# A change to a kernel

A Trainium2 kernel in raw Bass. Each change is traced through the code before it is run; then its result is given, and at the end why.

## The inputs

From the reference program:

~~~python
kernel_name = 'mk_flamingo_gated_d4_seqx_r8_39d388'
~~~

The reference program's inputs, by name, type and shape:

~~~text
x: float32 [32, 64, 128]
ctx_768: float32 [32, 64, 96]
g_xattn: float32 [4]
g_ffn: float32 [4]
L0_xattn_Wq: float32 [128, 128]
L0_xattn_bq: float32 [128]
L0_xattn_Wk: float32 [96, 128]
L0_xattn_bk: float32 [128]
L0_xattn_Wv: float32 [96, 128]
L0_xattn_bv: float32 [128]
L0_ffn_w_gate: float32 [512, 128]
L0_ffn_w_up: float32 [512, 128]
L0_ffn_w_down: float32 [128, 512]
L1_xattn_ln1_g: float32 [128]
L1_xattn_ln1_b: float32 [128]
L1_xattn_ln2_g: float32 [96]
L1_xattn_ln2_b: float32 [96]
L1_xattn_Wq: float32 [128, 128]
L1_xattn_bq: float32 [128]
L1_xattn_Wk: float32 [96, 128]
L1_xattn_bk: float32 [128]
L1_xattn_Wv: float32 [96, 128]
L1_xattn_bv: float32 [128]
L1_xattn_Wo: float32 [128, 128]
L1_xattn_bo: float32 [128]
L1_ffn_gate_w: float32 [16, 128]
L1_ffn_w1: float32 [16, 128, 128]
L1_ffn_w2: float32 [16, 128, 128]
L1_ffn_shared_gu: float32 [256, 128]
L1_ffn_shared_down: float32 [128, 128]
L2_xattn_Wq: float32 [128, 128]
L2_xattn_Wk: float32 [96, 128]
L2_xattn_Wv: float32 [96, 128]
L2_xattn_Wo: float32 [128, 128]
L2_xattn_bo: float32 [128]
L2_ffn_w_gate: float32 [128, 8]
L2_ffn_w1: float32 [8, 128, 256]
L2_ffn_w3: float32 [8, 128, 256]
L2_ffn_w2: float32 [8, 256, 128]
L3_xattn_w_q: float32 [128, 128]
L3_xattn_b_q: float32 [128]
L3_xattn_w_k: float32 [96, 128]
L3_xattn_b_k: float32 [128]
L3_xattn_w_v: float32 [96, 128]
L3_xattn_b_v: float32 [128]
L3_xattn_w_o: float32 [128, 128]
L3_xattn_b_o: float32 [128]
L3_ffn_Wg: float32 [8, 128]
L3_ffn_W1: float32 [8, 352, 128]
L3_ffn_W2: float32 [8, 352, 128]
L3_ffn_W3: float32 [8, 128, 352]
~~~

## The kernel

This version passes the check below. Parts that the changes do not touch are left out, as marked.

~~~python
from contextlib import ExitStack
import numpy as np
import concourse.bass as bass
from concourse import mybir
F32 = mybir.dt.float32
BF16 = mybir.dt.bfloat16
F32R = mybir.dt.float32r
U32 = mybir.dt.uint32
I32 = mybir.dt.int32
ALU = mybir.AluOpType
ACT = mybir.ActivationFunctionType
AX = mybir.AxisListType
P = 128
SEQS, LEN, DIM = 32, 64, 128
CTX = 96
TILES = SEQS * LEN // P
# ... lines 17 to 24 left out
C_IDENT, C_HEAD, C_VALUE, C_SEQ, C_IOTA, C_ABOVE, C_ROW, C_SPILL, C_END = 0, 128, 132, 260, 388, 428, 556, 572, 595
EXPERTS, HALF, HBLOCKS = 8, 8, 23
# ... lines 27 to 59 left out
def build(nc, a, out):
    with ExitStack() as ctx:
        def sb(name, shape, dt=F32):
            return ctx.enter_context(nc.sbuf_tensor(name, shape, dt))
        def sem(name):
            return ctx.enter_context(nc.semaphore(name))
        x = sb("x", [P, TILES, DIM])
        const = sb("const", [P, C_END])
        ident = const[:, C_IDENT:C_HEAD]
# ... lines 69 to 117 left out
        space = sb("space", [P, 6144])
        q_nat = space[:, 0:1536].rearrange("p (n c) -> p n c", n=3)
        q_tmp = space[:, 1536:3072].rearrange("p (n c) -> p n c", n=3)
# ... lines 121 to 130 left out
        sil = space[:, 3072:4096].rearrange("p (r c) -> p r c", r=2)
        hid = space[:, 4096:5120].rearrange("p (r c) -> p r c", r=2)
        hq_t = space[:, 5120:6144].rearrange("p (r c) -> p r c", r=2)
        hq = sb("hq", [P, 2, INNER], BF16)
        hqT = sb("hqT", [P, 2, 4, P], BF16)
        xT = sb("xT", [P, TILES, P])
        v1 = xT
        gate_nat = sb("gate_nat", [16, 2, P])
        gate_w = sb("gate_w", [P, 3, 16])
        logit = sb("logit", [P, TILES, 16])
        cent = sb("cent", [P, TILES, 16])
        ex = sb("ex", [P, TILES, 16])
        rmax = sb("rmax", [P, TILES])
        rz = sb("rz", [P, TILES])
        rzi = sb("rzi", [P, TILES])
        best = sb("best", [P, TILES, 8])
        besti = sb("besti", [P, TILES, 8], U32)
        bestf = sb("bestf", [P, TILES, 8])
        wk = sb("wk", [P, TILES, 4])
        hit = sb("hit", [P, TILES, 16])
        hitw = sb("hitw", [P, TILES, 16])
        ew = sb("ew", [P, TILES, 17])
        w_nat = space[:, 3072:5376].rearrange("p (r k c) -> p r k c", r=2, k=3)
        w_raw = space[:, 5376:6144].rearrange("p (k c) -> p k c", k=2)
        w_mask = sb("w_mask", [P, 2, P])
        x_split = sb("x_split", [P, 2, TILES, P])
        x_hi, x_lo = x_split[:, 0, :, :].bitcast(F32R), x_split[:, 1, :, :].bitcast(F32R)
        w_hi, w_lo = sb("w_hi", [P, 2, 2, P], F32R), sb("w_lo", [P, 2, 2, P], F32R)
        w_dn = sb("w_dn", [P, 2, P])
        sg = sb("sg", [P, 2, 512])
        h = space[:, 0:3072].rearrange("p (r c q) -> p r c q", r=2, c=3)
        w_block = sb("w_block", [P, EXPERTS * (704 + 384)])
        empty = w_block[:, 0:HBLOCKS * ROW].rearrange("p (a d) -> p a d", d=ROW)
        xq, xqT = (w_block[:, 4400 + 1024 * r:4400 + 1024 * r + 1024].bitcast(BF16).rearrange("p (t q) -> p t q", q=P) for r in (1, 2))
# ... lines 165 to 171 stand in the diff
        b_note = b_x[:, :, 0:6].rearrange("p r (k c) -> p r k c", c=3)
        b_pick = sb("b_pick", [P, 2, 2, 2])
        b_meta = sb("b_meta", [P, 6, 2])
        b_to = sb("b_to", [P, 6], U32)
        y_rows = x_split
        hits = sb("hits", [P, 2, TILES, EXPERTS])
        hit_pos = sb("hit_pos", [P, 2, TILES, EXPERTS])
        counted = sb("counted", [P, TILES * EXPERTS])
        runs = sb("runs", [P, 2, HALF, EXPERTS])
        blocks_of = sb("blocks_of", [P, 4, EXPERTS])
        beyond = space[:, 5376:5376 + HBLOCKS * EXPERTS].rearrange("p (b e) -> p b e", e=EXPERTS)
        owner_f = sb("owner_f", [P, BLOCKS])
        owner = sb("owner", [1, BLOCKS], I32)
        slot_f = sb("slot_f", [P, 2, TILES])
        slot = sb("slot", [P, 2, TILES], U32)
        ps = ctx.enter_context(nc.psum_tensor("ps", [P, 8, 512], F32))
        p_score = ps[:, 0:4, 0:256]
        p_o, p_sum = ps[:, 5, 0:P], ps[:, 5, P:2 * P]
        p_in = ps[:, 6, 0:256]
        p_v = ps[:, 7, 0:256]
        setup_loaded, later_loaded = sem("setup_loaded"), sem("later_loaded")
        x_loaded, ctx_all_loaded, q_loaded = sem("x_loaded"), sem("ctx_all_loaded"), sem("q_loaded")
        setup_zero = sem("setup_zero")
        setup_pad = sem("setup_pad")
        setup_done, later_done = sem("setup_done"), sem("later_done")
        gates_done = sem("gates_done")
        ctx_loaded = [sem("ctx_loaded0"), sem("ctx_loaded1")]
        ln_link = sem("ln_link")
        xn_ready = sem("xn_ready")
        xnn_ready = sem("xnn_ready")
        row_done, row_copied, x_biased = sem("row_done"), sem("row_copied"), sem("x_biased")
        x_stats, ctx_stats, moe_stats = sem("x_stats"), sem("ctx_stats"), sem("moe_stats")
        in_turned, in_copied = sem("in_turned"), sem("in_copied")
        qk_projected, v_projected = sem("qk_projected"), sem("v_projected")
        qk_copied, v_copied = sem("qk_copied"), sem("v_copied")
        scored, top_ready, centered, exped = sem("scored"), sem("top_ready"), sem("centered"), sem("exped")
        p_turned, p_copied_act = sem("p_turned"), sem("p_copied_act")
        split_cleared = sem("split_cleared")
        roots_ready, k_spread = sem("roots_ready"), sem("k_spread")
        attended, sum_inverted, normed = sem("attended"), sem("sum_inverted"), sem("normed")
        o_turned, o_copied, y_done = sem("o_turned"), sem("o_copied"), sem("y_done")
        x_done = sem("x_done")
        qw_step, qw_rounded, qw_turned, qw_copied = sem("qw_step"), sem("qw_rounded"), sem("qw_turned"), sem("qw_copied")
        q_gu_ready, hs_top, hs_floor, q_stats = sem("q_gu_ready"), sem("hs_top"), sem("hs_floor"), sem("q_stats")
        q_down = sem("q_down")
        xq_asked, xq_scaled = sem("xq_asked"), sem("xq_scaled")
        xq_ready, xq_turned, xq_copied = sem("xq_ready"), sem("xq_turned"), sem("xq_copied")
        gu_ready, silu_done, hid_ready = sem("gu_ready"), sem("silu_done"), sem("hid_ready")
        hs_ready, hq_scaled, hq_ready = sem("hs_ready"), sem("hq_scaled"), sem("hq_ready")
        hq_turned, hq_copied = sem("hq_turned"), sem("hq_copied")
        moe_xn, x_turned, x_copied = sem("moe_xn"), sem("x_turned"), sem("x_copied")
        gate_turned, gate_copied = sem("gate_turned"), sem("gate_copied")
        logits_done, logits_copied = sem("logits_done"), sem("logits_copied")
        route_link, route_asked, route_exp = sem("route_link"), sem("route_asked"), sem("route_exp")
        w_loaded = [sem("w_loaded0"), sem("w_loaded1")]
        w_turned, w_copied = sem("w_turned"), sem("w_copied")
        w_part, w_turned2 = sem("w_part"), sem("w_turned2")
        units_up, units_silu, units_h = sem("units_up"), sem("units_silu"), sem("units_h")
        moe_y, moe_used = sem("moe_y"), sem("moe_used")
        x_masked, x_low, x_high = sem("x_masked"), sem("x_low"), sem("x_high")
        w_masked, w_low, w_high = sem("w_masked"), sem("w_low"), sem("w_high")
        stored = sem("stored")
# ... lines 234 to 240 stand in the diff
        quad_aggregated, quad_var_ready, quad_rooted = sem("quad_aggregated"), sem("quad_var_ready"), sem("quad_rooted")
        half_cleared = sem("half_cleared")
        pair_normed, pair_turned, pair_copied = sem("pair_normed"), sem("pair_turned"), sem("pair_copied")
        b_loaded = [sem(f"b_loaded{r}") for r in range(6)]
        b_turned, b_copied, b_up = sem("b_turned"), sem("b_copied"), sem("b_up")
        b_silu, b_hid = sem("b_silu"), sem("b_hid")
        b_down, y_copied = sem("b_down"), sem("y_copied")
        b_noted, b_weighed, b_aimed = sem("b_noted"), sem("b_weighed"), sem("b_aimed")
        rows_numbered = sem("rows_numbered")
        y_stored = [sem(f"y_stored{r}") for r in range(4)]
        y_loaded = [sem(f"y_loaded{g}") for g in range(4)]
        added, combined = sem("added"), sem("combined")
        added_pool, combined_pool = sem("added_pool"), sem("combined_pool")
        def dram(name, rows, wide):
            return nc.dram_tensor(name, (rows, wide), F32, kind="Internal").ap()
        expert_rows = [[dram(f"expert_rows{L}{h}", HBLOCKS * P, ROW) for h in range(2)] for L in (2, 3)]
        expert_results = [[dram(f"expert_results{L}{h}", 2 * HALF * P + HBLOCKS * P, DIM) for h in range(2)] for L in (2, 3)]
        ctx_d = a["ctx_768"].rearrange("(t b) s d -> t (b s) d", b=2)
        out_d = out.rearrange("(t b) s d -> (b s) t d", b=2)
        class Moe:
            def __init__(self, layer, experts, shared, pieces, turned):
                self.layer, self.experts, self.shared = layer, experts, shared
                self.pieces, self.turned = pieces, turned
                self.passes = experts + shared
                self.units = 4 * len(pieces)
        MOES = {1: Moe(1, 16, 1, [(0, 128)], True)}
        base_units, base_passes, base_turned, base_loads = {}, {}, {}, {}
        u = p_ = tn = 0
        for L, m in MOES.items():
            base_units[L], base_passes[L], base_turned[L] = u, p_, tn
# ... lines 271 to 318 left out
        def att_pool(pool, A):
            def body(at):
# ... lines 321 to 334 left out
                if A.L == 3 and (i := at(4)) is not None:
                    if i.t < 4:
                        add_late(pool, BLOCK[2], i.t)
# ... lines 338 to 340 left out
                if step in (1, 5):
                    quad_roots(pool, step // 4, 4 * BLOCK[A.L].n + step // 4 + 1)
                if step in (1, 2, 5, 6):
                    norm_pair(pool, BLOCK[A.L], (1, 2, 5, 6).index(step))
# ... lines 345 to 427 left out
        def heads_vector(dve, A):
            def body(at):
# ... lines 430 to 457 left out
                if step in (1, 5):
                    aggregate_quad(dve, BLOCK[A.L], step // 4)
                if step == 8:
                    choose_experts(dve, BLOCK[A.L], 0)
                if step == 9:
                    place_rows(dve, BLOCK[A.L], 0)
# ... lines 464 to 479 left out
        def norm_roots(dve, first, last=None, done=None, tiles=range(TILES)):
# ... lines 481 to 506 left out
        def att_scalar(act, A):
            def body(at):
                if (i := at(5)) is not None:
                    free_again(act, attended, A.base, i, 2)
                    act.wait_ge(p_turned, A.base + i.t + 1)
                    act.copy(probT[:, i.par, 0, :], ps[:, 4, 0:P]).then_inc(p_copied_act, 1)
                if (i := at(1)) is not None:
# ... lines 514 to 520 left out
                    else:
                        act.copy(inT[:, r, 0, :], p_in[:, 0:P])
                        act.copy(ctxT[:, i.t, :], p_in[:, P:2 * P]).then_inc(in_copied, 1)
                if A.L == 1 and (i := at(6)) is not None:
                    act.wait_ge(o_turned, A.obase + i.t + 1)
                    free_again(act, y_done, A.obase, i, 2)
                    act.copy(oT[:, i.par, :], A.p_oT).then_inc(o_copied, 1)
# ... lines 528 to 540 left out
        def heads_scalar(act, A):
            def body(at):
                def copy_probs(i, half):
                    act.wait_ge(p_turned, A.base2 + 2 * i.t + half + 1)
                    act.copy(probT[:, i.par, 4 * half:4 * half + 4, :],
# ... lines 546 to 549 left out
                if (i := at(2)) is not None:
# ... lines 551 to 558 left out
                    act.copy(vz[:, i.t % 4, :, :, :].rearrange("p n m c -> p n (m c)").rearrange("p n (q c) -> p n q c", c=16)[:, :, 0:4:3, :],
# ... lines 560 to 563 left out
                if (i := at(1)) is not None:
                    act.wait_ge(in_turned, A.base + i.t + 1)
                    free_again(act, qk_projected, A.base, i, 2)
                    act.copy(inT[:, i.par, 0, :], p_in[:, 0:P]).then_inc(in_copied, 1)
# ... lines 568 to 570 left out
                if step in (2, 3, 6, 7):
                    copy_pair(act, BLOCK[A.L], (2, 3, 6, 7).index(step))
                if step == 8:
                    copy_logits(act, BLOCK[A.L], 0)
                if step == 9:
                    choice_weights(act, BLOCK[A.L], 0)
            tile_steps(act, body, ATT_DEPTH)
        def att_tensor(pe, A):
            wq, wk_, wv, wo = (att_w[:, A.L, n, :] for n in range(4))
            def body(at):
                if (i := at(5)) is not None:
                    pe.wait_ge(exped, A.base + i.t + 1)
                    free_again(pe, p_copied_act, A.base, i, 1)
                    pe.transpose(ps[:, 4, 0:P], prob[:, i.par, 0:P], ident).then_inc(p_turned, 1)
# ... lines 585 to 588 left out
                if (i := at(1)) is not None:
# ... lines 590 to 596 left out
                    pe.transpose(p_in[:, 0:P], (xnn if A.L == 1 else xn)[:, r, :], ident)
                    pe.transpose(p_in[:, P:2 * P], (ctx_norm if A.L == 1 else ctx_nat)[:, r, :], ident).then_inc(in_turned, 1)
                if A.L == 1 and (i := at(6)) is not None:
                    pe.wait_ge(normed, A.base + i.t + 1)
                    free_again(pe, o_copied, A.obase, i, 1)
                    pe.transpose(A.p_oT, on[:, i.par, :], ident).then_inc(o_turned, 1)
# ... lines 603 to 624 left out
        def heads_tensor(pe, A):
            wq, wk_, wv, wo = (att_w[:, A.L, n, :] for n in range(4))
            def body(at):
                def turn_probs(i, half):
                    free_again(pe, p_copied_act, A.base2 + half, i, 1, per=2)
                    for m in range(4):
                        last = pe.transpose(ps[:, 4, P * m:P * m + P], prob[:, i.par, 512 * half + P * m:512 * half + P * m + P], ident)
# ... lines 632 to 643 left out
                if (i := at(2)) is not None:
# ... lines 645 to 649 left out
                    if pairs_turned_until(i.t + 2 - 10):
                        pe.wait_ge(pair_copied, BLOCK[A.L].n * 8 + pairs_turned_until(i.t + 2 - 10))
# ... lines 652 to 659 left out
                if (i := at(1)) is not None:
# ... lines 661 to 663 left out
                    pe.transpose(p_in[:, 0:P], xn[:, i.par, :], ident).then_inc(in_turned, 1)
# ... lines 665 to 690 left out
                if step in (2, 3, 6, 7):
                    pe.wait_ge(v_copied, A.base + min(step + 9, TILES))
                    turn_pair(pe, BLOCK[A.L], (2, 3, 6, 7).index(step))
                if step == 8:
                    pe.wait_ge(v_copied, A.base + TILES)
                    route_logits(pe, BLOCK[A.L], 0)
                if step == 9:
                    rank_rows(pe, BLOCK[A.L], 0)
# ... lines 699 to 800 left out
        def qff_turn_weights(act):
            for n in range(3):
                act.wait_ge(qw_turned, n + 2)
                act.copy(qw[:, n, :], p16[:, 1024 * (n % 2):1024 * (n % 2) + 512]).then_inc(qw_copied, 1)
        def qff_scalar(act):
# ... lines 806 to 811 left out
            for g in range(4):
# ... lines 813 to 815 left out
                act.copy(xqT[:, 4 * g:4 * g + 4, :], p16[:, 1024 * (g % 2):1024 * (g % 2) + 512].rearrange("p (t q) -> p t q", q=P)).then_inc(xq_copied, 1)
            act.wait_ge(q_gu_ready, 1)
            def body(at):
# ... lines 819 to 828 left out
                if (i := at(3)) is not None:
                    act.wait_ge(hq_turned, i.t + 1)
                    free_again(act, q_down, 0, i, 2)
                    act.copy(hqT[:, i.par, :, :], p_hq.rearrange("p (c q) -> p c q", q=P)).then_inc(hq_copied, 1)
# ... lines 833 to 894 left out
        def weights_sync(sp, M, n):
            r = n.par
            wait_free(sp, w_turned, 0, 1, n)
            if isinstance(n.n, int) and n.n == 0:
                gu = a["L1_ffn_shared_gu"]
                sp.dma_start(w_nat[:, r, 0, 0:P], gu[0:P, :]).then_inc(w_loaded[r], 16)
                sp.dma_start(w_nat[:, r, 1, 0:P], gu[P:2 * P, :]).then_inc(w_loaded[r], 16)
                sp.dma_start(w_nat[:, r, 2, 0:P], a["L1_ffn_shared_down"]).then_inc(w_loaded[r], 16)
            else:
                sp.dma_start(w_nat[:, r, 0, 0:P], a["L1_ffn_w1"][n.n - 1]).then_inc(w_loaded[r], 16)
                sp.dma_start(w_nat[:, r, 2, 0:P], a["L1_ffn_w2"][n.n - 1]).then_inc(w_loaded[r], 16)
# ... lines 906 to 911 left out
        def turn_weights(pe, M, n):
            L, r = M.layer, n.par
            pe.wait_ge(w_loaded[r], 16 * loads_until(L, n, n.half))
            wait_free(pe, w_copied, base_turned[L], 1, n, 1)
            pe.transpose(ps[:, BANK_T, 0:P], w_nat[:, r, 0, 0:P], ident)
            if isinstance(n.n, int) and n.n == 0:
                pe.transpose(ps[:, BANK_T, P:2 * P], w_nat[:, r, 1, 0:P], ident)
            pe.transpose(ps[:, BANK_T + 1, 0:P], w_nat[:, r, 2, 0:P], ident).then_inc(w_turned, 1)
        def turn_tokens(pe, L):
            for k in range(2):
                last = pe.transpose(ps[:, 7, 16 * k:16 * k + 16], gate_nat[:, k, :], ident[0:16, 0:16])
# ... lines 923 to 925 left out
            for g in range(4):
# ... lines 927 to 929 left out
                for j in range(4):
                    last = pe.transpose(ps[:, BANK_G[g % 2], P * j:P * j + P], xn_all[:, 4 * g + j, :], ident)
                last.then_inc(x_turned, 1)
            for g in range(4):
                pe.wait_ge(x_copied, 4 * (L - 1) + g + 1)
                for t in range(4 * g, 4 * g + 4):
                    last = pe.matmul(ps[:, BANK_Y[1], 16 * t:16 * t + 16], xT[:, t, :], gate_w[:, L - 1, :], start=True, stop=True)
            last.then_inc(logits_done, 1)
        def copy_tokens(act, L):
            act.wait_ge(gate_turned, 1)
            act.copy(gate_w[:, 0:3:2, :], ps[:, 7, 0:32].rearrange("p (k e) -> p k e", k=2)).then_inc(gate_copied, 1)
            copy_weights(act, MOES[1], Pass(0, 0, 0, 0))
            for g in range(4):
                act.wait_ge(x_turned, 4 * (L - 1) + g + 1)
                act.copy(xT[:, 4 * g:4 * g + 4, :], ps[:, BANK_G[g % 2], :].rearrange("p (t q) -> p t q", q=P)).then_inc(x_copied, 1)
            split_scalar(act, MOES[1], Pass(0, 0, 0, 0))
            for g in range(4):
                act.wait_ge(x_masked, g + 1)
                act.copy(x_hi[:, 4 * g:4 * g + 4, :], xn_all[:, 4 * g:4 * g + 4, :]).then_inc(x_high, 1)
            act.wait_ge(logits_done, L)
            act.copy(logit[:, :, :], ps[:, BANK_Y[1], 0:256].rearrange("p (t e) -> p t e", e=16)).then_inc(logits_copied, 1)
            act.wait_ge(route_asked, 1)
            act.activation(ex[:, :, :], cent[:, :, :], ACT.Exp).then_inc(route_exp, 1)
        def moe_tensor(pe, M):
            L, nc_ = M.layer, len(M.pieces)
# ... lines 955 to 959 left out
            def body(n, more):
# ... lines 961 to 965 left out
                def down(g):
# ... lines 967 to 970 left out
                    for j in range(4):
                        for c, (off, size) in enumerate(M.pieces):
                            last = pe.matmul(ps[:, BANK_Y[g % 2], P * j:P * j + P], h[0:size, g % 2, c, P * j:P * j + P],
                                             w_dn[0:size, r, :], start=(c == 0), stop=(c == nc_ - 1))
                    last.then_inc(moe_y, 1)
                for g in range(4):
                    for c, (off, size) in enumerate(M.pieces):
# ... lines 978 to 983 left out
                        for kind, bank in enumerate((BANK_G, BANK_U)[:2 if up else 1]):
                            p_unit = ps[0:size, bank[s], :]
                            pe.matmul(p_unit, w_hi[:, r, kind, off:off + size], high, start=True, stop=False)
                            pe.matmul(p_unit, w_hi[:, r, kind, off:off + size], low, start=False, stop=False)
                            last = pe.matmul(p_unit, w_lo[:, r, kind, off:off + size], high, start=False, stop=True)
# ... lines 989 to 998 left out
        def moe_scalar(act, M):
            L, nc_ = M.layer, len(M.pieces)
            ub, yb = base_units[L], 4 * base_passes[L]
            copy_tokens(act, L)
            def body(n, more):
                r = n.par
                up = L != 1 or (isinstance(n.n, int) and n.n == 0)
                for g in range(4):
                    for c, (off, size) in enumerate(M.pieces):
                        k = g * nc_ + c
                        act.wait_ge(units_up, ub + M.units * n.n + k + 1)
                        if up:
                            if ub + M.units * n.least + k - 1 > 0:
                                act.wait_ge(units_h, ub + M.units * n.n + k - 1)
                            act.activation(sg[0:size, k % 2, :], ps[0:size, BANK_G[k % 2], :], ACT.Silu).then_inc(units_silu, 1)
                        else:
                            wait_free_group(act, moe_y, yb, n, g, 2)
                            act.activation(h[0:size, g % 2, c, :], ps[0:size, BANK_G[k % 2], :], ACT.Silu).then_inc(units_h, 1)
# ... lines 1017 to 1021 left out
        def copy_weights(act, M, n):
            L, r = M.layer, n.par
# ... lines 1024 to 1026 left out
            if isinstance(n.n, int) and n.n == 0:
                act.copy(w_raw[:, 0:2, 0:P], ps[:, BANK_T, 0:256].rearrange("p (k q) -> p k q", k=2))
            else:
                act.copy(w_raw[:, 0, 0:P], ps[:, BANK_T, 0:P])
            act.copy(w_dn[:, r, :], ps[:, BANK_T + 1, 0:P]).then_inc(w_copied, 1)
        def split_vector(dve, M, n):
            L, r = M.layer, n.par
# ... lines 1034 to 1043 left out
        def split_scalar(act, M, n):
            L, r = M.layer, n.par
# ... lines 1046 to 1049 left out
            act.copy(w_hi[:, r, kinds, 0:wide], w_mask[:, kinds, 0:wide]).then_inc(w_high, 1)
        def moe_vector(dve, M):
            L, nc_ = M.layer, len(M.pieces)
# ... lines 1053 to 1057 left out
            for g in range(4):
                some = slice(4 * g, 4 * g + 4)
                dve.wait_ge(x_copied, 4 * (L - 1) + g + 1)
                dve.tensor_scalar(xn_all[:, some, :].bitcast(U32), xT[:, some, :].bitcast(U32), HIGH_BITS, None,
                                  ALU.bitwise_and).then_inc(x_masked, 1)
                dve.wait_ge(x_masked, 4 * (L - 1) + g + 1)
                dve.tensor_tensor(x_lo[:, some, :], xT[:, some, :], xn_all[:, some, :], ALU.subtract).then_inc(x_low, 1)
# ... lines 1065 to 1096 left out
            def body(n, more):
# ... lines 1098 to 1112 left out
                for g in range(4):
                    for c, (off, size) in enumerate(M.pieces):
                        k = g * nc_ + c
                        if up:
                            dve.wait_ge(units_silu, sb_[L] + M.units * n.n + k + 1)
                            wait_free_group(dve, moe_y, yb, n, g, 2)
                            dve.tensor_tensor(h[0:size, g % 2, c, :], sg[0:size, k % 2, :], ps[0:size, BANK_U[k % 2], :],
# ... lines 1120 to 1124 left out
                    if g:
                        add(g - 1)
                add(3)
            expert_passes(dve, M, body)
        sb_ = {1: 0}
        route_links = [0]
        def wide(col, n):
            return col.unsqueeze(2).broadcast_to([P, TILES, n])
        def norm_tokens(dve, L):
            dve.wait_ge(x_stats, 16 * (L + 1))
            norm_roots(dve, 0)
            for g in range(4):
                for t in range(4 * g, 4 * g + 4):
                    ins = dve.tensor_scalar(xn_all[:, t, :], x[:, t, :], moments[:, 0, t, 0:1], rstd[:, 0, t:t + 1],
                                            ALU.subtract, ALU.mult)
                ins.then_inc(moe_xn, 1)
            def linked(ins):
                route_links[0] += 1
                ins.then_inc(route_link, 1)
                dve.wait_ge(route_link, route_links[0])
            return linked
        class Blocks:
            def __init__(self, layer, wide, pieces):
                self.layer, self.wide, self.pieces = layer, wide, pieces
                self.spans = [(128, slice(0, 256))] + [(size, slice(P * c, P * c + P)) for c, (off, size) in enumerate(pieces) if c == 2]
                self.n = layer - 2
                self.base = BLOCKS * self.n
                self.rows, self.results = expert_rows[self.n], expert_results[self.n]
                self.by_token = [r[0:2 * HALF * P, :].rearrange("(k p t) d -> k p t d", k=2, t=HALF) for r in self.results]
            def count(self, ring, r, b):
# ... lines 1155 to 1161 stand in the diff
            return col.unsqueeze(2).broadcast_to([P, HALF, n])
        def linked_route(dve, ins):
            route_links[0] += 1
            ins.then_inc(route_link, 1)
            dve.wait_ge(route_link, route_links[0])
        def aggregate_quad(dve, B, q):
            dve.wait_ge(x_stats, 16 * B.layer + 4 * q + 4)
            aggregate(dve, q)
        def aggregate(dve, q):
            for t in range(4 * q, 4 * q + 4):
                ins = dve.bn_aggr(moments[:, 0, t, :], stats[:, 0, t, :])
            ins.then_inc(quad_aggregated, 1)
        def quad_roots(pool, q, count):
            some = slice(4 * q, 4 * q + 4)
            pool.wait_ge(half_cleared, 1)
            pool.wait_ge(quad_aggregated, count)
            pool.tensor_scalar(quad_var[:, :], moments[:, 0, some, 1], EPS, None, ALU.add).then_inc(quad_var_ready, 1)
            pool.wait_ge(quad_var_ready, count)
            pool.tensor_tensor(rstd[:, 0, some], quad_var[:, :], minus_half[:, :], ALU.pow).then_inc(quad_rooted, 1)
            pool.wait_ge(quad_rooted, count)
        def norm_pair(eng, B, p):
            for t in range(2 * p, 2 * p + 2):
                ins = eng.tensor_scalar(xn_all[:, t, :], x[:, t, :], moments[:, 0, t, 0:1], rstd[:, 0, t:t + 1],
                                        ALU.subtract, ALU.mult)
            ins.then_inc(pair_normed, 1)
        def pair_bank(p):
            return ps[:, 7, 256:512] if p < 4 or p % 2 else ps[:, 4, 256:512]
        def turn_pair(pe, B, p):
            pe.wait_ge(pair_normed, 8 * B.n + p + 1)
            lag = 1 if p < 5 else 2
            if 8 * B.n + p + 1 - lag > 0:
                pe.wait_ge(pair_copied, 8 * B.n + p + 1 - lag)
            for j in range(2):
                last = pe.transpose(pair_bank(p)[:, P * j:P * j + P], xn_all[:, 2 * p + j, :], ident)
            last.then_inc(pair_turned, 1)
        def copy_pair(act, B, p):
            act.wait_ge(pair_turned, 8 * B.n + p + 1)
            act.copy(xT[:, 2 * p:2 * p + 2, :], pair_bank(p).rearrange("p (t q) -> p t q", q=P)).then_inc(pair_copied, 1)
        def route_logits(pe, B, h):
            pe.wait_ge(pair_copied, 8 * B.n + 4 * h + 4)
            for j in range(HALF):
                last = pe.matmul(ps[:, 7, 384 + 16 * j:400 + 16 * j], xT[:, HALF * h + j, :], gate_w[:, B.layer - 1, :], start=True, stop=True)
            last.then_inc(logits_done, 1)
        def copy_logits(act, B, h):
            act.wait_ge(logits_done, 2 * B.n + h + 2)
            act.copy(logit[:, half_tiles(h), :], ps[:, 7, 384:512].rearrange("p (t e) -> p t e", e=16)).then_inc(logits_copied, 1)
        def choice_weights(act, B, h):
            if B.layer == 2:
                act.wait_ge(route_asked, h + 2)
                act.activation(rz[:, half_tiles(h)], rmax[:, half_tiles(h)], ACT.Tanh, scale=0.5).then_inc(route_exp, 1)
        def choose_experts(dve, B, h):
            E, some = EXPERTS, half_tiles(h)
# ... lines 1214 to 1217 left out
            if B.layer == 2:
# ... lines 1219 to 1229 left out
        def rank_rows(pe, B, h):
            wide = HALF * EXPERTS
# ... lines 1232 to 1235 left out
        def place_rows(dve, B, h):
            E, some, wide = EXPERTS, half_tiles(h), HALF * EXPERTS
            gate = gates[:, 4 + B.layer:5 + B.layer]
# ... lines 1239 to 1271 left out
            if B.layer == 2:
# ... lines 1273 to 1288 left out
        def blocks_vector(dve, B):
            dve.wait_ge(x_stats, 16 * (B.layer + 1))
# ... lines 1291 to 1295 left out
            for s in range(BLOCKS + 2):
                if s < BLOCKS:
# ... lines 1298 to 1310 left out
                    for size, some in B.spans:
                        ins = dve.tensor_tensor(b_hT[0:size, s % 2, some], sg[0:size, s % 2, some], ps[0:size, BANK_BU[s % 2], some], ALU.mult)
# ... lines 1313 to 1322 left out
                        dve.wait_ge(y_loaded[j // 2], 32 * (B.n + 1))
                    else:
                        dve.wait_ge(added, 4 * B.n + j + 1)
                    for t in range(2 * j, 2 * j + 2):
                        ins = dve.tensor_tensor(x[:, t, :], x[:, t, :], y_rows[:, k, t, :], ALU.add)
                    ins.then_inc(combined if k else added, 1)
                if B.layer == 2 and 42 <= s < 46:
                    dve.wait_ge(combined, s - 42 + 1)
                    for t in range(2 * (s - 42), 2 * (s - 42) + 2):
                        ins = dve.bn_stats(stats[:, 0, t, :], x[:, t, :])
                    linked_route(dve, ins)
        def add_results(eng, g, k):
            for t in range(4 * g, 4 * g + 4):
                ins = eng.tensor_tensor(x[:, t, :], x[:, t, :], y_rows[:, k, t, :], ALU.add)
            return ins
        def combine(dve, B, groups):
            for g in groups:
                dve.wait_ge(y_loaded[g], 32 * (B.n + 1))
                add_results(dve, g, 0).then_inc(added, 1)
                dve.wait_ge(added, 9)
                add_results(dve, g, 1).then_inc(combined, 1)
                dve.wait_ge(combined, 9)
        def add_late(pool, B, j):
            pool.wait_ge(y_loaded[2 + j // 2], 32 * (B.n + 1))
            for k, done in enumerate((added_pool, combined_pool)):
                for t in range(HALF + 2 * j, HALF + 2 * j + 2):
                    ins = pool.tensor_tensor(x[:, t, :], x[:, t, :], y_rows[:, k, t, :], ALU.add)
                ins.then_inc(done, 1)
                pool.wait_ge(done, j + 1)
        def combine_pool(pool, B, g):
            pool.wait_ge(y_loaded[g], 32 * (B.n + 1))
# ... lines 1354 to 1376 stand in the diff
                act.wait_ge(w3_copied, EXPERTS)
            for s in range(-1, BLOCKS):
                if s + 1 < BLOCKS:
                    if s >= 1:
                        act.wait_ge(b_up, B.base + s)
                    if (s + 1) % HBLOCKS == 0:
                        act.wait_ge(owners_ready, 2 * B.n + (s + 1) // HBLOCKS + 1)
                    expert = act.value_load(owner[0:1, s + 1:s + 2], min_val=0, max_val=EXPERTS - 1)
                    act.copy(b_w[:, (s + 1) % 2, 0:2 * W], w_up[:, bass.ds(expert, 1), 0:2 * W].rearrange("p a n -> p (a n)"))
                    act.wait_ge(b_turned, B.base + s + 2)
                    act.copy(b_xT[:, (s + 1) % 2, :], ps[:, BANK_X, 0:P]).then_inc(b_copied, 1)
                if s >= 0:
                    act.wait_ge(b_up, B.base + s + 1)
                    if s >= 2:
                        act.wait_ge(b_hid, B.base + s - 1)
# ... lines 1392 to 1426 stand in the diff
            def turn_rows(b):
                pe.wait_ge(b_loaded[b % 6], 16 * B.count(6, b % 6, b))
                if b >= 1:
                    pe.wait_ge(b_copied, B.base + b)
                pe.transpose(ps[:, BANK_X, 0:P], b_x[:, b % 6, NOTE:ROW], ident).then_inc(b_turned, 1)
            expert = {}
            def own(b):
                if b == HBLOCKS:
                    pe.wait_ge(owners_ready, 2 * B.n + 2)
                expert[b] = pe.value_load(owner[0:1, b:b + 1], min_val=0, max_val=EXPERTS - 1)
            own(0)
            own(1)
            turn_rows(0)
            for s in range(BLOCKS + 2):
                if s + 1 < BLOCKS:
                    turn_rows(s + 1)
                if s < BLOCKS:
                    pe.wait_ge(b_copied, B.base + s + 1)
                    if s >= 2:
                        pe.wait_ge(b_hid, B.base + s - 1)
                    for k, bank in enumerate((BANK_BG, BANK_BU)):
                        for c, (off, size) in enumerate(B.pieces):
                            last = pe.matmul(ps[0:size, bank[s % 2], P * c:P * c + P],
                                             b_w[:, s % 2, W * k + off:W * k + off + size],
                                             b_xT[:, s % 2, :], start=True, stop=True)
                    last.then_inc(b_up, 1)
                if s >= 2:
                    b = s - 2
                    pe.wait_ge(b_hid, B.base + b + 1)
                    if b >= 2:
                        pe.wait_ge(y_copied, B.base + b - 1)
                    for c, (off, size) in enumerate(B.pieces):
                        last = pe.matmul(ps[:, BANK_BY[b % 2], 0:P], b_hT[0:size, b % 2, P * c:P * c + P],
                                         w_down[0:size, bass.ds(expert[b], 1), c, :].rearrange("p a n -> p (a n)"),
                                         start=(c == 0), stop=(c == nc_ - 1))
# ... lines 1462 to 1480 stand in the diff
                sp.wait_ge(y_stored[r], 16 * B.count(4, r, end - (end - r) % 4))
            for g in range(2 * h, 2 * h + 2):
                for k in range(2):
                    sp.dma_start(y_rows[:, k, 4 * g:4 * g + 4, :],
                                 B.by_token[h][k, :, 4 * (g % 2):4 * (g % 2) + 4, :]).then_inc(y_loaded[g], 16)
        def store_tokens(sp, g):
            sp.dma_start(out_d[:, 4 * g:4 * g + 4, :], x[:, 4 * g:4 * g + 4, :]).then_inc(stored, 16)
        def blocks_sync(sp, B):
            if B.layer == 3:
                for e in range(2, EXPERTS):
                    load_expert(sp, e)
            def load_rows(b):
                if b % HBLOCKS == 0:
                    sp.wait_ge(rows_placed[b // HBLOCKS], 16 * 2 * HALF * (B.n + 1))
                at = P * (b % HBLOCKS)
                sp.dma_start(b_x[:, b % 6, :], B.rows[b // HBLOCKS][at:at + P, :]).then_inc(b_loaded[b % 6], 16)
            for b in range(6):
                load_rows(b)
            for b in range(BLOCKS):
                if b + 6 < BLOCKS:
                    sp.wait_ge(b_turned, B.base + b + 1)
                    sp.wait_ge(b_aimed, B.base + b + 1)
# ... lines 1503 to 1508 stand in the diff
                    store_tokens(sp, g)
            load_results(sp, B, 1)
        def blocks_pool(pool, B):
            pool.wait_ge(rows_zeroed, 64)
            def place(t, k):
                to = bass.IndirectOffsetOnAxis(ap=slot[:, k, t:t + 1], axis=0)
                pool.indirect_dma_start(B.rows[t // HALF], to, sent[:, t, :], None).then_inc(rows_placed[t // HALF], 16)
            pool.wait_ge(pair_normed, 8 * B.n + 4)
            pool.wait_ge(slots_ready, 2 * B.n + 1)
            for j in range(2 * HALF):
                place(j // 2, j % 2)
            pool.wait_ge(pair_normed, 8 * B.n + 8)
            pool.wait_ge(slots_ready, 2 * B.n + 2)
            for j in range(4):
                place(HALF + j // 2, j % 2)
            for b in range(BLOCKS):
                pool.wait_ge(b_aimed, B.base + b + 1)
                pool.wait_ge(y_copied, B.base + b + 1)
                to = bass.IndirectOffsetOnAxis(ap=b_to[:, b % 6:b % 6 + 1], axis=0)
                pool.indirect_dma_start(B.results[b // HBLOCKS], to, b_y[:, b % 4, :], None).then_inc(y_stored[b % 4], 16)
                if b + 4 < 2 * HALF:
                    place(HALF + (b + 4) // 2, b % 2)
        NAMES = {0: ("L0_xattn_Wq", "L0_xattn_Wk", "L0_xattn_Wv", None),
                 1: ("L1_xattn_Wq", "L1_xattn_Wk", "L1_xattn_Wv", "L1_xattn_Wo"),
                 2: ("L2_xattn_Wq", "L2_xattn_Wk", "L2_xattn_Wv", "L2_xattn_Wo"),
                 3: ("L3_xattn_w_q", "L3_xattn_w_k", "L3_xattn_w_v", "L3_xattn_w_o")}
        COLS = [(0, 0, "L0_xattn_bq"), (0, 1, "L0_xattn_bk"), (1, 0, "L1_xattn_bq"), (1, 1, "L1_xattn_bk"),
                (3, 0, "L3_xattn_b_q"), (3, 1, "L3_xattn_b_k")]
        ROWS = [(0, 0, "L0_xattn_bv"), (1, 0, "L1_xattn_bv"), (1, 1, "L1_xattn_bo"), (2, 1, "L2_xattn_bo"),
                (3, 0, "L3_xattn_b_v"), (3, 1, "L3_xattn_b_o")]
# ... lines 1539 to 1544 left out
        def setup_sync(sp):
# ... lines 1546 to 1550 left out
            def weights(L):
                for k, name in enumerate(NAMES[L]):
# ... lines 1553 to 1606 left out
        def setup_vector(dve):
            dve.wait_ge(const_loaded, 16)
            dve.wait_ge(setup_loaded, SETUP)
            dve.wait_ge(setup_pad, 1)
            dve.tensor_copy(ident16[:, :], ident).then_inc(setup_done, 1)
        def later_pool(pool):
            pool.wait_ge(later_loaded, LATER)
            pool.memset(vz[:, :, :, :, :], 0.0)
            pool.memset(even_odd[:, :, :, :], 0.0).then_inc(split_cleared, 1)
            pool.wait_ge(split_cleared, 1)
            for L in range(2, 4):
                for j in range(2):
                    pool.tensor_copy(even_odd[:, L - 2, j, :].rearrange("p (a e c) -> p a e c", e=2, c=HEAD)[:, :, j, :],
                                     att_w[:, L, 2, :].rearrange("p (a e c) -> p a e c", e=2, c=HEAD)[:, :, j, :])
            pool.memset(sent[:, :, NOTE - 1], 0.0)
            pool.memset(minus_half[:, :], -0.5).then_inc(half_cleared, 1)
            pool.tensor_copy(sent[:, :, 2], row_number)
            pool.tensor_scalar(sent[:, :, 5], row_number, float(HALF * P), None, ALU.add).then_inc(rows_numbered, 1)
            for L in (1, 3):
                ins = pool.tensor_scalar(value_bias[:, L, :], ones[:, :], value_col[:, L:L + 1], None, ALU.mult)
            ins.then_inc(later_done, 1)
        block = ctx.enter_context(nc.Block())
        @block.sync
        def _(sp):
            later = setup_sync(sp)
            sp.wait_ge(setup_pad, 1)
            att_sync(sp, ATT[0])
            later()
            sp.wait_ge(zero_ready, 2)
            for n in range(2):
                for h in range(2):
                    sp.dma_start(expert_rows[n][h].rearrange("(p a) d -> p a d", p=P), empty[:, :, :]).then_inc(rows_zeroed, 16)
            sp.wait_ge(rows_zeroed, 64)
            sp.wait_ge(x_done, 32)
# ... lines 1641 to 1648 stand in the diff
            sp.wait_ge(combined_pool, 5)
            store_tokens(sp, 3)
            sp.wait_ge(stored, 64)
        @block.gpsimd
        def _(pool):
            setup_pool(pool)
            qff_round_weights(pool)
            later_pool(pool)
            qff_pool(pool)
            for L in (2, 3):
                att_pool(pool, ATT[L])
                blocks_pool(pool, BLOCK[L])
            combine_pool(pool, BLOCK[3], 3)
        @block.scalar
        def _(act):
            act.wait_ge(setup_loaded, SETUP)
            act.activation(gates[:, :], gates[:, :], ACT.Tanh).then_inc(gates_done, 1)
            for L in range(4):
                if L == 1:
                    act.wait_ge(later_loaded, LATER)
                    act.wait_ge(later_done, 1)
                if L < 2:
                    att_scalar(act, ATT[L])
                else:
                    heads_scalar(act, ATT[L])
                if L == 0:
                    qff_turn_weights(act)
                if L == 0:
                    qff_scalar(act)
                elif L == 1:
                    moe_scalar(act, MOES[1])
                else:
                    blocks_scalar(act, BLOCK[L])
        @block.tensor
        def _(pe):
# ... lines 1684 to 1686 left out
            for L in range(4):
# ... lines 1688 to 1702 left out
                else:
                    blocks_tensor(pe, BLOCK[L])
        @block.vector
        def _(dve):
# ... lines 1707 to 1709 left out
            for L in range(4):
# ... lines 1711 to 1715 left out
                else:
                    blocks_vector(dve, BLOCK[L])
            combine(dve, BLOCK[3], (2,))
_INS = ["x", "ctx_768", "g_xattn", "g_ffn",
# ... lines 1720 to 1729 left out
        "L3_ffn_Wg", "L3_ffn_W1", "L3_ffn_W2", "L3_ffn_W3"]
# ... lines 1731 to 1745 left out
~~~

## The check

Each version is built for the chip and then run in the instruction-level simulator with its race detector on. The run must end, and the outputs must be finite and agree with the reference within bounds. A version can fail by a data race, a semaphore race, a deadlock, NaN or inf, wrong values, a read of memory that it has not written, or a refusal by the build. The simulator fills memory that was never written with NaN and refuses most reads of bytes that still belong to an earlier tile.

## Change 1, to the kernel above

~~~diff
--- before.py
+++ after.py
@@ -165,7 +165,8 @@
         w_up = w_block[:, 0:EXPERTS * 704].rearrange("p (e n) -> p e n", e=EXPERTS)
         w_down = w_block[:, EXPERTS * 704:].rearrange("p (e c n) -> p e c n", e=EXPERTS, c=3)
         b_hT = space[:, 704:1472].rearrange("p (r n) -> p r n", r=2)
-        b_w = space[:, 3072:4480].rearrange("p (r n) -> p r n", r=2)
+        b_w = xT.rearrange("p t q -> p (t q)")[:, 0:1408].rearrange("p (r n) -> p r n", r=2)
+        w_store = [space[:, at:at + 1120] for at in (3072, 4192, 0, 1120)]
         b_xT = space[:, 1472:1728].rearrange("p (r q) -> p r q", r=2)
         b_y = space[:, 1728:2240].rearrange("p (r d) -> p r d", r=4)
         b_x = space[:, 2240:2240 + 6 * ROW].rearrange("p (r d) -> p r d", r=6)
@@ -234,7 +235,7 @@
         const_loaded = sem("const_loaded")
         zero_ready, rows_zeroed = sem("zero_ready"), sem("rows_zeroed")
         w2_loaded = sem("w2_loaded")
-        w3_loaded = [sem("w3_loaded0"), sem("w3_loaded1")]
+        w3_loaded = [sem(f"w3_loaded{r}") for r in range(4)]
         w3_turned, w3_copied = sem("w3_turned"), sem("w3_copied")
         hits_ready, ranked, slots_ready, owners_ready = sem("hits_ready"), sem("ranked"), sem("slots_ready"), sem("owners_ready")
         rows_placed = [sem("rows_placed0"), sem("rows_placed1")]
@@ -1155,7 +1156,7 @@
                 return self.n * len(range(r, BLOCKS, ring)) + b // ring + 1
         BLOCK = {2: Blocks(2, 256, [(0, 128), (128, 128)]), 3: Blocks(3, 352, [(0, 128), (128, 128), (256, 96)])}
         BANK_X, BANK_BG, BANK_BU, BANK_BY = 0, (1, 3), (2, 4), (6, 7)
-        BANK_W = ((0, 1, 5), (2, 3, 6))
+        BANK_W = ((0, 1, 5), (2, 3, 4))
         def half_tiles(h):
             return slice(HALF * h, HALF * h + HALF)
         def wide_half(col, n):
@@ -1354,23 +1355,23 @@
             add_results(pool, g, 0).then_inc(added_pool, 1)
             pool.wait_ge(added_pool, 5)
             add_results(pool, g, 1).then_inc(combined_pool, 1)
+        def copy_expert(act, e):
+            act.wait_ge(w3_turned, e + 1)
+            for k in range(2):
+                act.copy(w_up[:, e, 352 * k:352 * k + 352], ps[:, BANK_W[e % 2][k], 0:352])
+            act.copy(w_down[:, e, :, :], ps[:, BANK_W[e % 2][2], 0:384].rearrange("p (c q) -> p c q", q=P)).then_inc(w3_copied, 1)
         def blocks_scalar(act, B):
             W = B.wide
-            def copy_expert(e):
-                act.wait_ge(w3_turned, e + 1)
-                for k in range(2):
-                    act.copy(w_up[:, e, 352 * k:352 * k + 352], ps[:, BANK_W[e % 2][k], 0:352])
-                act.copy(w_down[:, e, :, :], ps[:, BANK_W[e % 2][2], 0:384].rearrange("p (c q) -> p c q", q=P)).then_inc(w3_copied, 1)
             if B.layer == 3:
-                for e in range(2):
-                    copy_expert(e)
+                for e in range(2, 4):
+                    copy_expert(act, e)
             for p in range(4, 8):
                 copy_pair(act, B, p)
             copy_logits(act, B, 1)
             choice_weights(act, B, 1)
             if B.layer == 3:
-                for e in range(2, EXPERTS):
-                    copy_expert(e)
+                for e in range(4, EXPERTS):
+                    copy_expert(act, e)
             if B.layer == 2:
                 act.wait_ge(w2_loaded, 64)
             else:
@@ -1392,35 +1393,38 @@
                     for size, some in B.spans:
                         ins = act.activation(sg[0:size, s % 2, some], ps[0:size, BANK_BG[s % 2], some], ACT.Silu)
                     ins.then_inc(b_silu, 1)
+            if B.layer == 2:
+                for e in range(2):
+                    copy_expert(act, e)
+        def turn_expert(pe, e):
+            r, bank = e % 4, BANK_W[e % 2]
+            pe.wait_ge(w3_loaded[r], 16 * 7 * (e // 4 + 1))
+            if e >= 2:
+                pe.wait_ge(w3_copied, e - 1)
+            for k in range(2):
+                for c, (off, size) in enumerate(BLOCK[3].pieces):
+                    at = 384 * k + P * c
+                    pe.transpose(ps[:, bank[k], off:off + size], w_store[r][0:size, at:at + P], ident[0:size, 0:size])
+            for c, (off, size) in enumerate(BLOCK[3].pieces):
+                last = pe.transpose(ps[0:size, bank[2], P * c:P * c + P], w_store[r][:, 768 + off:768 + off + size], ident)
+            last.then_inc(w3_turned, 1)
         def blocks_tensor(pe, B):
             L, W, nc_ = B.layer, B.wide, len(B.pieces)
             x_ready(pe, 2 * L + 1)
-            def turn_expert(e):
-                r = e % 2
-                pe.wait_ge(w3_loaded[r], 16 * 7 * (e // 2 + 1))
-                if e >= 2:
-                    pe.wait_ge(w3_copied, e - 1)
-                for k in range(2):
-                    for c, (off, size) in enumerate(B.pieces):
-                        pe.transpose(ps[:, BANK_W[r][k], off:off + size], w_nat[0:size, r, k, P * c:P * c + P], ident[0:size, 0:size])
-                for c, (off, size) in enumerate(B.pieces):
-                    last = pe.transpose(ps[0:size, BANK_W[r][2], P * c:P * c + P], w_nat[:, r, 2, off:off + size], ident)
-                last.then_inc(w3_turned, 1)
             if L == 3:
-                for e in range(2):
-                    turn_expert(e)
+                for e in range(2, 4):
+                    turn_expert(pe, e)
             pe.wait_ge(ranked, 2 * B.n + 1)
             pe.wait_ge(owners_ready, 2 * B.n + 1)
             for p in range(4, 8):
                 turn_pair(pe, B, p)
             route_logits(pe, B, 1)
             if L == 3:
-                for e in range(2, 4):
-                    turn_expert(e)
+                turn_expert(pe, 4)
             rank_rows(pe, B, 1)
             if L == 3:
-                for e in range(4, EXPERTS):
-                    turn_expert(e)
+                for e in range(5, EXPERTS):
+                    turn_expert(pe, e)
                 pe.wait_ge(w3_copied, EXPERTS)
             else:
                 pe.wait_ge(w2_loaded, 64)
@@ -1462,19 +1466,22 @@
                     last.then_inc(b_down, 1)
                 if s + 2 < BLOCKS:
                     own(s + 2)
+            if L == 2:
+                for e in range(2):
+                    turn_expert(pe, e)
         def blocks_weights(sp):
             for k, name in enumerate(("L2_ffn_w1", "L2_ffn_w3")):
                 sp.dma_start(w_up[:, :, 256 * k:256 * k + 256], a[name].rearrange("e d h -> d e h")).then_inc(w2_loaded, 16)
             for c in range(2):
                 sp.dma_start(w_down[:, :, c, :], a["L2_ffn_w2"][:, P * c:P * c + P, :].rearrange("e p d -> p e d")).then_inc(w2_loaded, 16)
         def load_expert(sp, e):
-            r = e % 2
-            if e >= 2:
-                sp.wait_ge(w3_turned, e - 1)
+            r = e % 4
+            if e >= 4:
+                sp.wait_ge(w3_turned, e - 3)
             for k, name in enumerate(("L3_ffn_W1", "L3_ffn_W2")):
                 for c, (off, size) in enumerate(BLOCK[3].pieces):
-                    sp.dma_start(w_nat[0:size, r, k, P * c:P * c + P], a[name][e, off:off + size, :]).then_inc(w3_loaded[r], 16)
-            sp.dma_start(w_nat[:, r, 2, 0:352], a["L3_ffn_W3"][e]).then_inc(w3_loaded[r], 16)
+                    sp.dma_start(w_store[r][0:size, 384 * k + P * c:384 * k + P * c + P], a[name][e, off:off + size, :]).then_inc(w3_loaded[r], 16)
+            sp.dma_start(w_store[r][:, 768:1120], a["L3_ffn_W3"][e]).then_inc(w3_loaded[r], 16)
         def load_results(sp, B, h):
             end = HBLOCKS * (h + 1) - 1
             for r in range(4):
@@ -1503,6 +1510,8 @@
                     load_rows(b + 6)
                 if b == 30:
                     load_results(sp, B, 0)
+                if B.layer == 2 and b in (14, 22):
+                    load_expert(sp, b // 22)
             if B.layer == 3:
                 sp.wait_ge(combined, 8)
                 for g in range(2):
@@ -1641,8 +1650,6 @@
             blocks_weights(sp)
             moe_sync(sp, MOES[1])
             blocks_sync(sp, BLOCK[2])
-            for e in range(2):
-                load_expert(sp, e)
             blocks_sync(sp, BLOCK[3])
             sp.wait_ge(combined, 9)
             store_tokens(sp, 2)
~~~

### Trace

1. Hunks in order.
 - Allocation: `b_w` moves from `space[:, 3072:4480]` to the first 1408 columns of `xT`. `w_store` adds four 1120-column slots at 3072, 4192, 0 and 1120 of `space`.
 - `w3_loaded`: two semaphores become four.
 - `BANK_W`: the odd set changes from (2, 3, 6) to (2, 3, 4).
 - `copy_expert` is hoisted. Layer 3 scalar copies experts 2-3, then pairs 4-7 and logits, then 4-7. Layer 2 scalar ends with experts 0-1.
 - `turn_expert` is hoisted. Layer 3 tensor turns 2-3 before the pairs, 4 before `rank_rows`, 5-7 after. Layer 2 ends with 0-1.
 - `load_expert` uses ring 4 and `w_store`. Experts 0 and 1 load at b = 14 and 22 of layer 2; the old loads between the two `blocks_sync` calls go.

2. Load counts. Each expert issues 2 × 3 + 1 = 7 DMAs on `w3_loaded[e % 4]`. The wait is `16 * 7 * (e // 4 + 1)`: 112 for e = 0..3, 224 for e = 4..7. Slot reuse waits `w3_turned >= e - 3`: e = 4 waits 1, e = 7 waits 4. Expert e-4's transposes are exactly the e-3rd increment, so the old slot has been read. `b // 22` gives 0 at b = 14 and 1 at b = 22. Counts agree.

3. Is there a cycle? SP at the start of layer 3 loads 2..7, the last waiting for `w3_turned >= 4`. PE turns 0 and 1 at the end of layer 2 and 2 and 3 at the start of `blocks_tensor` for layer 3, before anything that needs layer 3's `load_rows`. Expert 2 waits `w3_copied >= 1`, expert 3 waits 2, both from the scalar engine's layer 2 tail. No cycle appears.

4. Does `b_w` in `xT` clobber tokens? In `blocks_scalar` the first `b_w` copy follows `copy_logits(act, B, 1)`, which waits `logits_done`. The PE matmuls that read `xT` end in that increment, and the Trainium skill's TensorE page says matmuls complete in program order. Next, layer 3's `copy_pair` writes `xT`. The scalar engine has by then passed `act.wait_ge(b_up, B.base + s + 1)` at s = 45, so the last `b_w` matmuls are done. Size 2 × 704 = 1408 fits 2048.

5. `w_store` overlaps. Slots 0 and 1 end at 5312, below `beyond` at 5376; `b_x` starts at 2240. Slots 2 and 3 cover 0:2240, over `b_hT`, `b_xT` and `b_y`. Layer 3's load of expert 2 follows layer 2's `load_results(sp, B, 1)`, which waits for `y_stored` of the last blocks, so those buffers are finished. For experts 6 and 7, the layer 3 block loop on PE starts after `pe.wait_ge(w3_copied, EXPERTS)`, and the scalar engine's `b_xT` writes follow `copy_expert(act, 7)`. Whether layer 3's heads use `space[:, 0:2240]` stands in lines left out.

6. PSUM at the end of layer 2. Expert 0 writes banks 0, 1, 5; expert 1 banks 2, 3, 4. PE has passed `pe.wait_ge(b_hid, B.base + b + 1)` for b = 45, so the silu reads of banks 1 and 3 and the multiply reads of 2 and 4 are done; bank 0 was closed by `b_copied`. Banks 6 and 7, whose y copies may remain, are avoided. Layer 3's heads on the scalar engine copy `inT` only after both `copy_expert` calls in queue order, and the projections need that input; the exact PE waits are partly left out.

7. PSUM at the start of layer 3's blocks. PE order is expert 2 (banks 0, 1, 5), expert 3 (2, 3, 4), waits on `ranked` and `owners_ready`, then `turn_pair` for p = 4..7. Expert 3's last part writes `ps[0:size, bank[2], P * c:P * c + P]` for c = 0, 1, 2: bank 4, columns 0:384. Now `pair_bank(4)`: p < 4 is false and p % 2 is 0, so it returns `ps[:, 4, 256:512]`. The pair's transposes and expert 3's down block share columns 256:384 of bank 4. Under the old set, expert 1's down block sat in bank 6, where no pair goes.

8. Does anything make PE wait for the scalar engine's read of expert 3? With B.n = 1, `turn_pair(pe, B, 4)` waits `pair_normed >= 13`, and with lag 1, `pair_copied >= 12`. The twelfth `pair_copied` is p = 3 of layer 3, done in `heads_scalar` at step 7, before `copy_expert(act, 2)` runs. `ranked >= 3` and `owners_ready >= 3` concern half 0, placed during step 9 of the heads. `pair_normed` comes from `norm_pair` on x and the moments, which needs no `w3_copied`. The only waits on `w3_copied` printed are PE's: `e - 1` inside `turn_expert` and the final EXPERTS. Expert 3 waited for 2; the first wait that reaches 3 is expert 4's, after all four pairs, and 4 is expert 5's.

9. The scalar side: `copy_expert(act, 3)` waits `w3_turned >= 4`, copies banks 2 and 3, then reads `ps[:, 4, 0:384]`. Meanwhile PE, once it has issued expert 3, may go straight to pair 4 and write bank 4. The read and write touch the same bytes with no semaphore between them. The skill's PSUM page also makes any TensorE write beside a ScalarE read in one bank and quadrant a collision. Pair 6 is different: it waits `pair_copied >= 13`, which is pair 4's copy, behind expert 3's on the scalar queue. So pair 4 alone is open.

10. Could the values survive? If PE runs ahead, part c = 2 of expert 3's `w_down` holds token values and the result would be wrong; if the scalar engine is first, values are right. Either way the order is missing. Expert 5 also uses bank 4 but comes after `rank_rows`, when pair 6 has long been copied.

11. Other operands: the 96-row transposes use `ident[0:size, 0:size]` as before, and all new tiles are fp32, legal for PE and DMA. Nothing there stands out.

12. Weighing: counts, slots and the `b_w` move close on printed waits. The deciding fault is bank 4 columns 256:384, written by pair 4 while the scalar engine's copy of expert 3 is unordered against it. It is met in layer 3 before any output is compared, so the race detector should report it first; wrong values are the lesser alternative. The forecast is a failure by a data race in PSUM.

Verdict before the run: it fails with a data race (chance of passing: 6 in 100).

### Result

The version failed with a data race.

~~~text
PsumBankConflict: PSUM bank conflict (core 0): PE WRITE(ps) and the earlier Activation READ(ps) both use PSUM bank 4, partitions 0-31, and nothing orders them: the earlier instruction is Activation instruction #801 and engine PE is only synchronized with Activation instructions through #795.
Prior Instruction I-4118 : ACT TensorCopy out=[dt.float32@w_block_set+6784:[[8704, 128], [1, 384]]] in=[dt.float32@ps_set+2048:[[4096, 128], [1, 384]]]  update:S[w3_copied]++1
Current Instruction I-10513 :  PE Matmult wait:S[pair_copied]>=12 out=[dt.float32@ps_set+2304:[[4096, 128], [1, 128]]] in=[dt.float32@const_set:[[595, 128], [1, 128]], dt.float32@sent_set+1087:[[2160, 128], [1, 128]]] start_tensor_calc=True stop_tensor_calc=True is_transpose=True tile_size=(128, 128) tile_position=(0, 0) 
~~~

## Trying a fix

Steps 7 to 9 found it. Instruction I-4118 is expert 3's `w_down` copy (offset 5632 + 3 * 384 = 6784); I-10513 is pair 4's transpose, waiting only for `pair_copied` 12. PE needs `w3_copied` at 4 first; bank 6 would meet layer 2's last `y_copied` reads.

~~~diff
--- before.py
+++ after.py
@@ -1415,4 +1415,5 @@
                 for e in range(2, 4):
                     turn_expert(pe, e)
+                pe.wait_ge(w3_copied, 4)
             pe.wait_ge(ranked, 2 * B.n + 1)
             pe.wait_ge(owners_ready, 2 * B.n + 1)
~~~

The fourth `w3_copied` comes from the copy that reads bank 4, so all pairs follow it. The scalar engine makes that copy before pair 4 and needs only `w3_turned` 4, already issued, so no cycle arises. Expert 5 reuses bank 4 after pair 6 was copied. The remaining risk is `rank_rows`, whose bank is left out: were it bank 4, expert 5 could meet the vector engine's read. The printed waits on `ranked` before the pairs make bank 7 likelier. Chance of passing: 83 in 100.

The patched version passed the check.

The run confirms that waiting for the fourth `w3_copied` orders pair 4 after the scalar read, without a deadlock; the patched version was not run on a chip. It cures the fault and keeps the change. Only pairs 4 to 7 follow the wait, not "all pairs", and bank 6 is a hazard for expert 1, not 3, so expert 3's bank could move instead. The bank of `rank_rows` was a guess at left-out lines.

## Why change 1 failed

The deciding rule is that of the PSUM page of the Trainium skill: two engines on one bank and quadrant must be ordered. That page reports a hardware error and mostly wrong reads when the two accesses overlap in time, so a chip could go wrong here too. Before the change, every odd expert's down weights went to bank 6, which `pair_bank` never returns, so these pairs needed no wait on `w3_copied`.

The trace in hindsight. The verdict is right, and steps 7 to 9 decided it. Step 8 has a false aside: "The only waits on `w3_copied` printed are PE's"; `act.wait_ge(w3_copied, EXPERTS)` stands in `blocks_scalar` too. It comes after expert 7's copy, so it orders nothing here. The numbers 112 and 224, 5312, and 1408 of 2048 recount. Steps 5 and 6 left the layer 3 heads' use of `space` and some PE waits to lines left out. The patched version keeps those placements, and the check found no fault in them.

To carry over. When weight preparation is moved ahead of other work on the tensor engine, list the PSUM bank of every write that follows before the next wait that orders the tensor engine after the copy, whichever semaphore carries it. Compare each with the bank still being read, including helper choices such as `pair_bank`.
